# A change to a kernel

A Trainium2 kernel in raw Bass. Each change is traced through the code before it is run; then its result is given, and at the end why.

## The inputs

From the reference program:

~~~python
kernel_name = 'mk_adj_preln_d2_adj_256_10ca76'
~~~

The reference program's inputs, by name, type and shape:

~~~text
x: float32 [8, 2048, 256]
adj: int32 [2048, 2048]
L0_gnn_Wq: float32 [256, 256]
L0_gnn_bq: float32 [256]
L0_gnn_Wk: float32 [256, 256]
L0_gnn_bk: float32 [256]
L0_gnn_Wv: float32 [256, 256]
L0_gnn_bv: float32 [256]
L0_gnn_Wo: float32 [256, 256]
L0_gnn_bo: float32 [256]
L0_gnn_gamma: float32 [256]
L0_gnn_beta: float32 [256]
L1_gnn_W: float32 [4, 256, 64]
L1_gnn_a: float32 [4, 128]
~~~

## The kernel

This version passes the check below. Parts that the changes do not touch are left out, as marked.

~~~python
from contextlib import ExitStack
import concourse.bass as bass
from concourse import mybir
ALU = mybir.AluOpType
ACT = mybir.ActivationFunctionType
AX = mybir.AxisListType
F32 = mybir.dt.float32
F32R = mybir.dt.float32r
BF16 = mybir.dt.bfloat16
I32 = mybir.dt.int32
I8 = mybir.dt.int8
F8 = mybir.dt.float8e4
P = 128
F = 256
FH = F // P
N = 2048
NB = 8
H = 4
D = F // H
PAIRS = H // 2
BLK = N // P
TW = 512
T = N // TW
TB = TW // P
CHUNK = 256
KPC = CHUNK // P
# ... lines 27 to 34 left out
CPH = CH // 2
BSTEPS = T * STEPS
GPH = CPH * PAIRS
GROUPS = BSTEPS // KPC
# ... lines 39 to 43 left out
GAP, GAPG = 18, 9
MASK_AT = 15
STATS_AT = (-32, -25, -18, -11)
H_AT = (-27, -20, -13, -6)
READ_AT, INV_AT, SPLIT_AT = 2, (2, 2, 3, 3), 4
PICKS = ((5, 1), (6, 0), (6, 1), (7, 1), (8, 0), (8, 1), (9, 1), (10, 1))
RES_AT, HB_AT = 1, 4
OUT_AT, STAT2_AT, AGGR2_AT, RSQRT2_AT = 11, 12, 14, (15, 15, 16, 17)
YN_AT, AFFINE_AT = (19, 21), 28
TAILG = GROUPS + AFFINE_AT + 2
XSTATS_AT, RSQRT_AT, TURN_AT = (6, 8, 22, 24), (54, 55, 56, 57), (58, 59, 60, 61)
def ln_moments(dve, link, mv, stats, eps_var, rows, n):
    for j in range(n):
        ins = dve.bn_stats(stats[:, j, :], rows(j))
    link(ins)
    dve.memset(eps_var, 0.0)
    for j in range(n):
        ins = dve.bn_aggr(mv[:, j, :], stats[:, j, :])
    link(ins)
def ln_rsqrt(dve, link, part, y, a, eps_var, mv):
    if part == 0:
        link(dve.tensor_scalar(eps_var, mv[:, :, 1], EPS, None, ALU.add))
        link(dve.tensor_scalar(y.bitcast(I32), eps_var.bitcast(I32), -0.5, MAGIC, ALU.mult, ALU.add))
    else:
        link(dve.scalar_tensor_tensor(out=a, in0=y, scalar=-0.5, in1=y, op0=ALU.mult, op1=ALU.mult))
        link(dve.tensor_tensor(a, a, eps_var, ALU.mult))
        link(dve.scalar_tensor_tensor(out=y, in0=a, scalar=1.5, in1=y, op0=ALU.add, op1=ALU.mult))
def linker(dve, chain, before, part=None):
    count = [0 if part is None else 2 + (2 + 3 * (part - 1) if part else 0)]
    def link(ins):
        count[0] += 1
# ... lines 75 to 81 stand in the diff
        def ps(name, shape, dt=F32):
# ... lines 83 to 97 stand in the diff
        v_sb = sb("v_sb", [P, BLK, F])
        stats = sb("stats", [P, TB, 6])
        mv = sb("mv", [P, BLK, 2])
        var = sb("var", [P, BLK])
# ... lines 102 to 107 left out
        r_f = sb("r_f", [P, TW])
        r_s = sb("r_s", [P, TW], F32R)
        ctxT = sb("ctxT", [P, PAIRS, TW])
        xr = sb("xr", [P, 2, TB, F])
        hy = sb("hy", [P, 2, TB, F])
        st2 = sb("st2", [P, TB, 6])
        mv2 = sb("mv2", [P, TB, 2])
# ... lines 115 to 120 stand in the diff
        psM = ps("psM", [P, TW])
        const_in = sem("const_in")
# ... lines 123 to 126 left out
        ident_done = sem("ident_done")
        consts_done = sem("consts_done")
        pool_chain = sem("pool_chain")
        x_in = [sem(f"x_in{i}") for i in range(T)]
        ln_chain, ln2_chain = sem("ln_chain"), sem("ln2_chain")
        stats_done = sem("stats_done")
        h_done = sem("h_done")
        tr_done = sem("tr_done")
        hT_done = [sem(f"hT_done{c}") for c in range(FH)]
# ... lines 136 to 138 left out
        v_done = sem("v_done")
        qproj_done = sem("qproj_done")
        q_done = sem("q_done")
# ... lines 142 to 153 left out
        norm_done = sem("norm_done")
# ... lines 155 to 159 left out
        y_done = sem("y_done")
        stats2_done = sem("stats2_done")
# ... lines 162 to 167 stand in the diff
        STRIPS, LATE = BLK // 2, 10
        def strip_at(m):
# ... lines 170 to 172 left out
        x1_v = x1.rearrange("b (t j p) f -> b t p j f", p=P, j=TB)
        HALVES = 2 * T
# ... lines 175 to 187 left out
        def tile_at(k, off):
            t, r = divmod(k - off, 2 * GPH)
            return t - 1 if r == 0 and 1 <= t <= T else None
        def picked(k, where):
# ... lines 192 to 200 stand in the diff
            return K_AT[t - 1] + 1 if t else 0
        def tile_of(v, b, t):
            return v[b:b + 1, t:t + 1].rearrange("o q p j f -> (o q p) j f")
        block = ctx.enter_context(nc.Block())
        @block.sync
        def _(sp):
# ... lines 207 to 218 left out
            def load_residual(b, t):
                n = b * T + t
                if n >= 2:
                    sp.wait_ge(o_done, n - 1)
                else:
                    sp.wait_ge(strip_done, (T - 1) * STRIPS)
                sp.dma_start(xr[:, n % 2], tile_of(x_v, b, t)).then_inc(xr_in[n % 2], 16)
            def store(b, t):
# ... lines 227 to 232 stand in the diff
                sp.dma_start(dst, src.rearrange("(c p) n -> p c n", p=P)).then_inc(const_in, 16)
            sp.dma_start(b_q[:, :], bq).then_inc(const_in, 16)
            sp.dma_start(b_k[:, :], bk).then_inc(const_in, 16)
            for dst, src in ((b_v, bv), (b_o, bo), (g_row, gamma), (be_row, beta)):
                sp.dma_start(dst[:, :], src.partition_broadcast(P)).then_inc(const_in, 16)
# ... lines 238 to 243 stand in the diff
                        load_x(1, t)
                load_strip(m)
            load_residual(0, 0)
            load_residual(0, 1)
            for b in range(nb):
                for t in range(T):
# ... lines 250 to 261 stand in the diff
            def chain(ins):
                count[0] += 1
                ins.then_inc(pool_chain, 1)
                pool.wait_ge(pool_chain, count[0])
            chain(pool.memset(ident[:, :], 0.0))
            pool.affine_select(out=ident[:, :], in_=ident[:, :], compare_op=ALU.not_equal, fill=1.0,
                               base=0, pattern=[[-1, P]], channel_multiplier=1).then_inc(ident_done, 1)
# ... lines 269 to 359 left out
        def _(act):
# ... lines 361 to 384 left out
            def follow(b, k):
# ... lines 386 to 410 left out
                for i in range(2):
                    t = tile_at(k, YN_AT[i])
                    if t is not None:
                        n = b * T + t
                        act.wait_ge(stats2_done, n + 1)
                        for j in (2 * i, 2 * i + 1):
                            ins = act.activation(hy[:, n % 2, j, :], hy[:, n % 2, j, :], ACT.Identity,
# ... lines 418 to 423 stand in the diff
                if v in H_AT:
                    turn_h(0, H_AT.index(v))
                prepare(0, v)
                if v == MASK_AT:
                    act.wait_ge(adj_in[1], 16)
                    act.activation(mask[:, 8:16, 0:TW], stage[1], ACT.Copy,
                                   bias=-CLIP_RAW, scale=2 * CLIP_RAW).then_inc(mask_done[1], 1)
            act.wait_ge(mask_done[0], 1)
            act.wait_ge(mask_done[1], 1)
            for b in range(nb):
                for k in groups_of(b):
# ... lines 435 to 438 left out
                    if k < GROUPS:
                        for s in (2 * k, 2 * k + 1):
                            n = b * BSTEPS + s
                            act.wait_ge(clip_done, n + 1)
                            act.activation(e_sb[:, n % ES], e_sb[:, n % ES], ACT.Exp, scale=SCALE).then_inc(exp_done, 1)
                    if b + 1 < nb:
                        if k in TURN_AT:
# ... lines 446 to 451 stand in the diff
            def link(ins):
                count[0] += 1
                ins.then_inc(ln_chain, 1)
                dve.wait_ge(ln_chain, count[0])
# ... lines 456 to 557 left out
            def norm_output(b, k):
# ... lines 559 to 573 left out
                for part in range(4):
                    if tile_at(k, RSQRT2_AT[part]) is not None:
                        ln_rsqrt(dve, link2, part, rs2[:, :], tmp2[:, :], var2[:, :], mv2)
# ... lines 577 to 582 stand in the diff
                first_norms(v)
                prepare(0, v)
                if v == MASK_AT:
                    dve.wait_ge(adj_in[0], 16)
                    dve.tensor_scalar(mask[:, 0:8, 0:TW], stage[0], 2 * CLIP_RAW, -CLIP_RAW,
                                      ALU.mult, ALU.add).then_inc(mask_done[0], 1)
# ... lines 589 to 591 left out
            for b in range(nb):
                for k in groups_of(b):
# ... lines 594 to 604 left out
                        norm_output(bb, kk)
                    if b + 1 < nb:
# ... lines 607 to 612 stand in the diff
                for c in range(FH):
                    ins = pe.matmul(out, left(c), right(c), start=c == 0, stop=c == FH - 1)
                return ins
            def turn(b, t, first):
                pe.wait_ge(h_done, b * T + t + 1)
# ... lines 618 to 625 left out
            def prepare(b, v, first):
                n = b * (T * PAIRS)
                for t in range(T):
# ... lines 629 to 647 left out
                    if 0 <= j < TB // 2:
                        pe.wait_ge(k_done, n + t * PAIRS + j + 1)
                        for a in range(2):
                            nodes = slice((2 * j + a) * P, (2 * j + a + 1) * P)
                            ins = product(psS[:, 1, j, a * F:(a + 1) * F], lambda c: hT[:, t % 2, c, nodes],
                                          lambda c: w_s[:, FH + c, :])
                        ins.then_inc(vproj_done, 1)
            def scores(b, s):
# ... lines 656 to 661 stand in the diff
                if s == 1:
                    pe.wait_ge(v_done, (b + 1) * (BLK // 2))
                for i in range(2):
                    rows = slice(64 * i, 64 * i + 64)
# ... lines 666 to 680 left out
            def denominators(b, ch):
# ... lines 682 to 691 left out
                else:
                    pe.wait_ge(esum_done, q + PAIRS)
# ... lines 694 to 696 left out
                ins.then_inc(sums_done, 1)
            def broadcast(b, half, i):
# ... lines 699 to 704 stand in the diff
                    pe.wait_ge(norm_done, h * GPH + i)
                rows = slice(64 * (i % PAIRS), 64 * (i % PAIRS) + 64)
                pe.matmul(psM[:, :], pick[rows, i, :], r_s[rows, :], start=True, stop=True).then_inc(bcast_done, 1)
            def project(b, k):
                for j in range(2):
                    t = tile_at(k, OUT_AT + j)
                    if t is not None:
                        n = b * T + t
                        if j == 0:
                            pe.wait_ge(ctx_done, b * CTX + ctx_until(2 * GPH * (t + 1) - 1))
                        else:
                            pe.wait_ge(y_done, 2 * n + 1)
                        for a in range(2):
                            col = (2 * j + a) * P
                            for pair in range(PAIRS):
# ... lines 720 to 725 stand in the diff
            for v in range(GAP):
                prepare(0, v, True)
            pe.wait_ge(consts_done, 1)
            for b in range(nb):
                for k in groups_of(b):
# ... lines 731 to 747 left out
                    for bb, kk in alive(b, k):
                        project(bb, kk)
# ... lines 750 to 787 stand in the diff
        def ps(name, shape, dt=F32):
# ... lines 789 to 801 stand in the diff
        var = sb("var1", [P, BLK])
# ... lines 803 to 810 stand in the diff
        mx_p = sb("mx_p", [P, H])
# ... lines 812 to 820 stand in the diff
        rden = sb("rden", [P, 2, TB])
        o_sb = sb("o_sb", [P, BLK, F])
        em = sb("em", [P, 2, TB, F])
        xo = sb("xo", [P, TB, F])
# ... lines 825 to 858 stand in the diff
        mid_done = sem("mid_done")
        xy_done = sem("xy_done")
# ... lines 861 to 875 left out
        out_done = [sem(f"out_done{t}") for t in range(T)]
        x_v = x1.rearrange("b (t j p) f -> b t p j f", p=P, j=TB)
# ... lines 878 to 890 stand in the diff
            return [(b, (s - LN0 - at) // LN_STEP) for b, s in preparing(g)
                    if 0 <= s - LN0 - at < T * LN_STEP and (s - LN0 - at) % LN_STEP == 0]
        block = ctx.enter_context(nc.Block())
        @block.sync
        def _(sp):
# ... lines 896 to 900 left out
            def exchange_max(b):
                sp.wait_ge(mxp_done, b + 1)
                sp.dma_start(mx_d[b].rearrange("(p h) -> p h", h=H), mx_p[:, :]).then_inc(mx_out, 16)
                sp.wait_ge(mx_out, 16 * (b + 1))
                if b >= 1:
                    sp.wait_ge(d_done, b)
                sp.dma_start(mxB[:, :], mx_d[b].partition_broadcast(P)).then_inc(mx_in, 16)
            def store_ei(b):
                sp.wait_ge(eis_done, b + 1)
                for kb in range(BLK):
                    sp.dma_start(ei_d[b, :, kb * P:(kb + 1) * P], eiT[kb * H:(kb + 1) * H, :]).then_inc(ei_out, 16)
# ... lines 912 to 918 left out
            def load_xo(b, t):
                if b or t:
                    sp.wait_ge(fin_done, b * T + t)
                sp.dma_start(xo[:, :, :], tile_of(x_v, b, t)).then_inc(xo_in, 16)
# ... lines 923 to 932 stand in the diff
                for b, s in preparing(g):
                    if s == EJ_W + 1:
# ... lines 935 to 948 left out
        def _(pool):
# ... lines 950 to 961 left out
            def divide(UN):
                b, u = divmod(UN, U)
                hd, t = divmod(u, T)
# ... lines 965 to 968 left out
                pool.tensor_tensor(o_sb[:, blocks, hd * D:(hd + 1) * D], r[:, :, 0, 0:D],
                                   rden[:, UN % 2, :][:, :, None].to_broadcast([P, TB, D]), ALU.mult).then_inc(o_done, 1)
            def finish(b, t):
                rows = slice(TB * t, TB * t + TB)
# ... lines 973 to 982 stand in the diff
                if g % KCH == 3 and 0 <= (g - 7) // 4 < nb * U:
                    divide((g - 7) // 4)
# ... lines 985 to 988 left out
                for b, hd, br in weighed(g, MULT_W):
                    n = b * (2 * H) + 2 * hd + br
                    f = xf[:, br]
# ... lines 992 to 998 stand in the diff
                    n = b * (2 * H) + 2 * hd + br
                    pool.wait_ge(hi_done, n + 1)
                    pool.tensor_tensor(xf[:, br], xf[:, br], xy[:, hd % 2, br, :, 0, :], ALU.subtract).then_inc(rest_done, 1)
        @block.scalar
        def _(act):
            def signs(n, part):
                V, c = divmod(n, KCH)
                b, hd = V // SU, V % SU // TH
# ... lines 1007 to 1025 left out
            for g in range(FIRST, LAST):
                n, part = divmod(g + SIGN_LEAD, 2)
                for b, t in tile_at(g, HT_AT1):
                    act.wait_ge(tr_done, b * T + t + 1)
                    act.activation(hT[:, :, :], psP[:, :, :], ACT.Copy).then_inc(hT_done, 1)
                for i in range(2):
                    for b, t in tile_at(g, COPY_AT1[i]):
                        pair = (b * T + t) * 2 + i
# ... lines 1034 to 1040 stand in the diff
                        act.wait_ge(eiT_done, b + 1)
                        if b:
                            act.wait_ge(ei_out, 16 * BLK * b)
                        act.activation(eiT[:, :], psP[0:BLK * H, 0, 0:P], ACT.Copy).then_inc(eis_done, 1)
                    if s == EXP_W:
                        act.wait_ge(d_done, b + 1)
# ... lines 1047 to 1066 left out
        def _(dve):
            count = [0]
            def chain(ins):
                count[0] += 1
                ins.then_inc(ln_chain, 1)
                dve.wait_ge(ln_chain, count[0])
# ... lines 1073 to 1099 left out
            def low(b, hd, br):
                dve.wait_ge(mid_done, b * (2 * H) + 2 * hd + br + 1)
                mid, lo = (xy[:, hd % 2, br, :, i, :] for i in (1, 2))
                dve.tensor_tensor(lo, xf[:, br], mid, ALU.subtract).then_inc(xy_done, 1)
            def edge_terms(b):
                for i in range(2):
                    dve.wait_ge(wh_done[i], 2 * T * (b + 1))
# ... lines 1107 to 1114 stand in the diff
                dve.wait_ge(mx_in, 16 * (b + 1))
                if b:
                    dve.wait_ge(xf_done, b * (2 * H))
                if b >= 2:
                    dve.wait_ge(o_done, U * (b - 1))
                chain(dve.tensor_reduce(mx[:, :], mxB[:, :].rearrange("p (q h) -> p h q", h=H), AX.X, ALU.max))
                chain(dve.tensor_scalar(cen[:, :], mx[:, :], -SHIFT, None, ALU.add))
                cen_bc = cen[:, None, :].to_broadcast([P, BLK, H])
                dve.tensor_tensor(xq[:, 0], ejb[:, b % 2], cen_bc, ALU.subtract)
# ... lines 1124 to 1145 stand in the diff
                for b, t in tile_at(g, H_AT1):
                    norm(b, t)
                for i in range(2):
                    for b, t in tile_at(g, COPY_AT1[i]):
                        pair = (b * T + t) * 2 + i
# ... lines 1151 to 1157 stand in the diff
                        for part in range(4):
                            ln_rsqrt(dve, chain, part, rs[:, :], tmp[:, :], var[:, :], mv)
# ... lines 1160 to 1181 left out
        def _(pe):
            def work(g):
# ... lines 1184 to 1190 left out
                for j in range(TB):
# ... lines 1192 to 1194 left out
                    for k in range(KC):
                        kb = KC * c + k
                        for br, part in enumerate((pos, neg)):
                            ins = pe.matmul(psA[:, i % BANKS, br * PARTS * XW:(br + 1) * PARTS * XW],
                                            part[:, n % RING, k, tt * TW + j * P:tt * TW + (j + 1) * P],
                                            xy[:, hd % 2, br, kb].rearrange("p c e -> p (c e)"),
                                            start=kb == 0 and br == 0, stop=kb == BLK - 1, skip_group_check=True)
                    if c == KCH - 1:
# ... lines 1203 to 1210 stand in the diff
                for b, t in tile_at(g, TR_AT1):
                    pe.wait_ge(h_done, b * T + t + 1)
                    if t == 0 and b:
                        pe.wait_ge(eis_done, b)
# ... lines 1215 to 1222 left out
                for i in range(2):
                    for b, t in tile_at(g, WH_AT1[i]):
# ... lines 1225 to 1229 left out
                        for k in range(2):
                            nodes = slice((2 * i + k) * P, (2 * i + k + 1) * P)
# ... lines 1232 to 1235 left out
                for b, s in preparing(g):
                    if s == EIT_W:
                        pe.wait_ge(ei_done, b + 1)
                        for k in range(2):
                            pe.wait_ge(wh_done[k], 2 * T * (b + 1))
                        pe.transpose(psP[0:BLK * H, 0, 0:P], eis[:, :, :].rearrange("p k h -> p (k h)"), ident[:, :])\
# ... lines 1242 to 1250 stand in the diff
    from concourse.bass_utils import run_bass_kernel_spmd
    given = {k: np.asarray(v) for k, v in inputs.items()}
# ... lines 1253 to 1265 left out
        args.append(nc.dram_tensor(name, v.shape, mybir.dt.from_np(v.dtype), kind="ExternalInput").ap())
# ... lines 1267 to 1270 left out
~~~

## The check

Each version is built for the chip and then run in the instruction-level simulator with its race detector on. The run must end, and the outputs must be finite and agree with the reference within bounds. A version can fail by a data race, a semaphore race, a deadlock, NaN or inf, wrong values, a read of memory that it has not written, or a refusal by the build. The simulator fills memory that was never written with NaN and refuses most reads of bytes that still belong to an earlier tile.

## Change 1, to the kernel above

~~~diff
--- before.py
+++ after.py
@@ -75,7 +75,74 @@
         ins.then_inc(chain, 1)
         dve.wait_ge(chain, before + count[0])
     return link
-def layer0(nc, mask, x, adjT, wqT, wkT, wvT, woT, bq, bk, bv, bo, gamma, beta, x1, nb):
+W1 = D + 2
+XW = D + 1
+PARTS = 3
+KC = 4
+KCH = BLK // KC
+TT = 2
+TH = T // TT
+SW = TT * TW
+SU = H * TH
+U = SU * TT
+SLOTS = U * KCH
+RING = 2 * KCH
+BANKS = 6
+ALPHA = 0.2
+SHIFT = 60.0
+EDGE = 0x40
+SIGN_LEAD = 10
+MASK_LEAD = 8
+LN0, LN_STEP = -8, 12
+H_AT1, TR_AT1, HT_AT1, WH_AT1, COPY_AT1 = 1, 3, 5, (7, 11), (9, 13)
+RS_W = 41
+EJ_W = 42
+EIT_W, EIC_W = 43, 44
+CEN_W, EXP_W, XQV_W = 46, 47, 48
+MULT_W = (48, 1, 14, 30)
+HI_W = (51, 3, 18, 34)
+REST_W = (52, 4, 19, 35)
+MID_W = (54, 6, 21, 37)
+LO_W = (55, 7, 22, 38)
+ELU_W = tuple(SLOTS - 6 + KCH * t for t in range(T))
+PREP_FROM = -20
+GAPX = 8
+NORM1_AT, TURN1_AT, WH1_AT = (6, 10, 14, 18), (18, 19, 23, 27), (19, 23, 27, 31)
+RS1_AT, EJ1_AT, EIT1_AT, CEN1_AT, EXP1_AT, XQV1_AT = (6, 7, 8, 9), 22, 35, 38, 40, 41
+WALL_AT = 2
+class Between:
+    def __init__(self, nc, ctx, nb):
+        def sb(name, shape, dt=F32):
+            return ctx.enter_context(nc.sbuf_tensor(name, shape, dt))
+        def sem(name):
+            return ctx.enter_context(nc.semaphore(name))
+        self.mask = sb("mask", [P, BLK, N], I8)
+        self.ident = sb("ident", [P, P])
+        self.w_all = sb("w_all", [P, FH, H, W1])
+        self.wh0 = sb("wh0", [P, BLK, H, W1])
+        self.ejb = sb("ejb", [P, 2, BLK, H])
+        self.xq = sb("xq", [P, 2, BLK, H])
+        self.xqv = sb("xqv", [P, 2, BLK, H])
+        self.cq = sb("cq", [P, 2, 2, BLK, H])
+        self.ei_d = nc.dram_tensor("ei_between", [nb, H, N], F32).ap()
+        self.mx_d = nc.dram_tensor("max_between", [nb, P * H], F32).ap()
+        self.x_in = [sem(f"x1_in{i}") for i in range(2)]
+        self.h_done = sem("h1_done")
+        self.tr_done = sem("tr1_done")
+        self.hT_done = sem("hT1_done")
+        self.wh_proj = sem("wh_proj")
+        self.wh_done = [sem(f"wh_done{i}") for i in range(2)]
+        self.ei_done = sem("ei_done")
+        self.mxp_done = sem("mxp_done")
+        self.mx_out = sem("mx_out")
+        self.mx_in = sem("mx_in")
+        self.eiT_done = sem("eiT_done")
+        self.eis_done = sem("eis_done")
+        self.ei_out = sem("ei_out")
+        self.d_done = sem("d_done")
+        self.q_done = sem("q1_done")
+        self.xqv_done = sem("xqv_done")
+def layer0(nc, two, x, adjT, wqT, wkT, wvT, woT, bq, bk, bv, bo, gamma, beta, w, a1, a2, x1, nb):
     with ExitStack() as ctx:
         def sb(name, shape, dt=F32):
             return ctx.enter_context(nc.sbuf_tensor(name, shape, dt))
@@ -83,15 +150,15 @@
             return ctx.enter_context(nc.psum_tensor(name, shape, dt))
         def sem(name):
             return ctx.enter_context(nc.semaphore(name))
+        mask, ident, w_all, wh, ejb, xq, xqv, cq = (two.mask, two.ident, two.w_all, two.wh0, two.ejb, two.xq, two.xqv, two.cq)
         w_s = sb("w_s", [P, 3 * FH, F])
         w_o = sb("w_o", [P, FH, F])
         b_q, b_k = sb("b_q", [P, PAIRS]), sb("b_k", [P, PAIRS])
         b_v, b_o, g_row, be_row = (sb(n, [P, F]) for n in ("b_v", "b_o", "g_row", "be_row"))
-        ident = sb("ident", [P, P])
         hot = sb("hot", [P, CPH, 32])
         lo_rows = sb("lo_rows", [P, 1])
         pick = sb("pick", [P, GPH, P], F32R)
-        xin = sb("xin", [P, T, TB, F])
+        xin = wh[:, :, :, :].rearrange("p k h e -> p (k h e)")[:, 0:BLK * F].rearrange("p (t j f) -> p t j f", t=T, j=TB)
         hT = sb("hT", [P, 2, FH, TW])
         qT = sb("qT", [P, PAIRS, N])
         kT = sb("kT", [P, PAIRS, N])
@@ -115,6 +182,15 @@
         rs2, nmr2 = sb("rs2", [P, TB]), sb("nmr2", [P, TB])
         tmp2 = sb("tmp2", [P, TB])
         var2 = sb("var2", [P, TB])
+        edge = sb("edge", [P, 4], I8)
+        mv1 = sb("mv_ahead", [P, BLK, 2])
+        rs1, tmp1, var1 = (sb(n, [P, BLK]) for n in ("rs_ahead", "tmp_ahead", "var_ahead"))
+        eis = sb("eis_ahead", [P, BLK, H])
+        mx_p, mx, cen = (sb(n, [P, H]) for n in ("mxp_ahead", "mx_ahead", "cen_ahead"))
+        mxB, eiT = hT[:, 0, 0, :], hT[0:BLK * H, 0, 1, 0:P]
+        adj_w, edge_w = mask[:, :, :].bitcast(I32), edge[:, :].bitcast(I32)
+        a_rows = r_f[:, :].rearrange("p (i h d) -> p i h d", i=2, h=H)
+        wa = ctxT[:, 1, 0:F].rearrange("p (h d) -> p h d", h=H)
         psS = ps("psS", [P, 2, 2, TW])
         psN = ps("psN", [P, PAIRS, TW])
         psD = ps("psD", [P, TW])
@@ -162,6 +238,13 @@
         yn_done = sem("yn_done")
         o_done = sem("o_done")
         x1_out = [sem(f"x1_out{i}") for i in range(2)]
+        w_in, w_chain = sem("w_in"), sem("w_chain")
+        edge_done = sem("edge_done")
+        x1_in, h1_done, tr1_done, hT1_done = two.x_in, two.h_done, two.tr_done, two.hT_done
+        wh_proj, wh_done, ei_done, mxp_done, mx_out, mx_in = (two.wh_proj, two.wh_done, two.ei_done, two.mxp_done,
+                                                             two.mx_out, two.mx_in)
+        eiT_done, eis_done, ei_out, d_done, q1_done, xqv_done = (two.eiT_done, two.eis_done, two.ei_out, two.d_done,
+                                                                two.q_done, two.xqv_done)
         stage = [e_sb[:, 0:4, :, :].rearrange("p s a w -> p (s a) w").bitcast(I32), num[:, 0:8, :].bitcast(I32)]
         adj_v = adjT.rearrange("(k p) n -> p k n", p=P)
         strip = [xr[:, i].rearrange("p j f -> p (j f)").bitcast(I32).rearrange("p (k w) -> p k w", k=2) for i in range(2)]
@@ -192,9 +275,12 @@
             return [(half_at(k, off), i) for i, (off, at) in enumerate(PICKS)
                     if at == where and half_at(k, off) is not None]
         def alive(b, k):
-            return [(b, k)] + ([(b - 1, k + GROUPS + GAPG)] if b and k + GROUPS + GAPG < TAILG else [])
+            before = k + GROUPS + gap(b - 1)
+            return [(b, k)] + ([(b - 1, before)] if b and before < TAILG else [])
+        def gap(b):
+            return GAPG + (GAPX if b == nb - 2 else 0)
         def groups_of(b):
-            return range(GROUPS + GAPG if b + 1 < nb else TAILG)
+            return range(GROUPS + gap(b) if b + 1 < nb else TAILG)
         def turned(t):
             return psN if t else psS[:, 0]
         def turned_at(t):
@@ -227,6 +313,15 @@
                 n = b * T + t
                 sp.wait_ge(o_done, n + 1)
                 sp.dma_start(tile_of(x1_v, b, t), hy[:, n % 2]).then_inc(x1_out[n % 2], 16)
+            def exchange_max():
+                sp.wait_ge(mxp_done, 1)
+                sp.dma_start(two.mx_d[0].rearrange("(p h) -> p h", h=H), mx_p[:, :]).then_inc(mx_out, 16)
+                sp.wait_ge(mx_out, 16)
+                sp.dma_start(mxB, two.mx_d[0].partition_broadcast(P)).then_inc(mx_in, 16)
+            def store_ei():
+                sp.wait_ge(eis_done, 1)
+                for kb in range(BLK):
+                    sp.dma_start(two.ei_d[0, :, kb * P:(kb + 1) * P], eiT[kb * H:(kb + 1) * H, :]).then_inc(ei_out, 16)
             load_x(0, 0)
             load_x(0, 1)
             for dst, src in ((w_s[:, 0:2], wkT), (w_s[:, 2:4], wvT), (w_s[:, 4:6], wqT), (w_o[:, :, :], woT)):
@@ -238,6 +333,10 @@
             load_x(0, 2)
             load_x(0, 3)
             load_adjacency()
+            for c in range(FH):
+                sp.dma_start(w_all[:, c, :, 0:D], w[c * P:(c + 1) * P, :, :]).then_inc(w_in, 16)
+            sp.dma_start(a_rows[:, 0], a1.partition_broadcast(P)).then_inc(w_in, 16)
+            sp.dma_start(a_rows[:, 1], a2.partition_broadcast(P)).then_inc(w_in, 16)
             for m in range((T - 1) * STRIPS):
                 if m == (T - 1) * STRIPS - LATE and nb > 1:
                     for t in range(T):
@@ -250,12 +349,22 @@
                     if t == T - 2 and b + 2 < nb:
                         for u in range(T):
                             load_x(b + 2, u)
+                    if t == T - 2 and b + 2 == nb:
+                        for i in range(2):
+                            sp.wait_ge(x1_out[i], T // 2 * 16)
+                        for u in range(T):
+                            sp.wait_ge(tr_done, (nb - 1) * T + u + 1)
+                            sp.dma_start(xin[:, u], tile_of(x1_v, 0, u)).then_inc(x1_in[u % 2], 16)
+                    if t == 0 and b + 1 == nb:
+                        exchange_max()
+                        store_ei()
                     store(b, t)
                     n = b * T + t + 2
                     if n < nb * T:
                         load_residual(n // T, n % T)
             for i in range(2):
                 sp.wait_ge(x1_out[i], nb * T // 2 * 16)
+            sp.wait_ge(ei_out, 16 * BLK)
         @block.gpsimd
         def _(pool):
             count = [0]
@@ -418,6 +527,26 @@
                                                  bias=nmr2[:, j:j + 1], scale=rs2[:, j:j + 1])
                         if i:
                             ins.then_inc(yn_done, 1)
+            def second_layer(v):
+                for t in range(T):
+                    if v == TURN1_AT[t] + (1 if t else 0):
+                        act.wait_ge(tr1_done, t + 1)
+                        act.activation(hT[:, t % 2], psN[:, :, :], ACT.Copy).then_inc(hT1_done, 1)
+                    for i in range(2):
+                        if v == WH1_AT[t] + 1 + i:
+                            act.wait_ge(wh_proj, 2 * t + i + 1)
+                            act.activation(wh[:, TB * t + 2 * i].rearrange("p h e -> p (h e)"),
+                                           psS[:, i, 0, 0:H * W1], ACT.Copy).then_inc(wh_done[0], 1)
+            def second_layer_terms(k):
+                if k == EIT1_AT:
+                    act.wait_ge(eiT_done, 1)
+                    act.activation(eiT, psM[0:BLK * H, 0:P], ACT.Copy).then_inc(eis_done, 1)
+                if k == EXP1_AT:
+                    act.wait_ge(d_done, 1)
+                    act.activation(xq[:, 1], xq[:, 0], ACT.Exp, scale=ALPHA)
+                    act.activation(xq[:, 0], xq[:, 0], ACT.Exp)
+                    act.activation(cq[:, 0, 0], cq[:, 0, 0], ACT.Exp, scale=1.0 - ALPHA)
+                    act.activation(cq[:, 0, 1], cq[:, 0, 1], ACT.Exp, scale=ALPHA - 1.0).then_inc(q1_done, 1)
             for v in range(-STEPS, GAP):
                 if v == K_AT[0]:
                     act.wait_ge(const_in, 16 * NCONST)
@@ -446,6 +575,10 @@
                             turn_h(b + 1, TURN_AT.index(k))
                         for v in (2 * (k - GROUPS), 2 * (k - GROUPS) + 1):
                             prepare(b + 1, v)
+                            if b + 2 == nb:
+                                second_layer(v)
+                    else:
+                        second_layer_terms(k)
         @block.vector
         def _(dve):
             count, count2 = [0], [0]
@@ -577,6 +710,54 @@
                         if part == 3:
                             dve.scalar_tensor_tensor(out=nmr2[:, :], in0=mv2[:, :, 0], scalar=-1.0, in1=rs2[:, :],
                                                      op0=ALU.mult, op1=ALU.mult).then_inc(stats2_done, 1)
+            def weights():
+                dve.wait_ge(w_in, 64)
+                wlink = linker(dve, w_chain, 0)
+                for c in range(FH):
+                    for part in range(2):
+                        wlink(dve.tensor_tensor(wa, w_all[:, c, :, 0:D], a_rows[:, part], ALU.mult))
+                        wlink(dve.tensor_reduce(w_all[:, c, :, D + part], wa, AX.X, ALU.add))
+            def second_layer(v):
+                for t in range(T):
+                    if v == NORM1_AT[t]:
+                        dve.wait_ge(x1_in[t % 2], 16 * (t // 2 + 1))
+                        ln_moments(dve, link, mv1[:, TB * t:TB * t + TB], stats, tmp1[:, 0:TB], lambda j: xin[:, t, j, :], TB)
+                        for j in range(TB):
+                            ins = dve.tensor_scalar(xin[:, t, j, :], xin[:, t, j, :], mv1[:, TB * t + j, 0:1], 0.0,
+                                                    ALU.subtract, ALU.max)
+                        ins.then_inc(h1_done, 1)
+                    for i in range(2):
+                        if v == WH1_AT[t] + 1 + i:
+                            dve.wait_ge(wh_proj, 2 * t + i + 1)
+                            dve.tensor_copy(wh[:, TB * t + 2 * i + 1].rearrange("p h e -> p (h e)"),
+                                            psS[:, i, 1, 0:H * W1]).then_inc(wh_done[1], 1)
+            def second_layer_terms(k):
+                if k in RS1_AT:
+                    ln_rsqrt(dve, link, RS1_AT.index(k), rs1[:, :], tmp1[:, :], var1[:, :], mv1)
+                if k == EJ1_AT:
+                    dve.wait_ge(wh_done[0], 2 * T)
+                    rows = rs1[:, :, None].to_broadcast([P, BLK, H])
+                    dve.tensor_tensor(eis[:, :, :], wh[:, :, :, D], rows, ALU.mult).then_inc(ei_done, 1)
+                    link(dve.tensor_tensor(ejb[:, 0], wh[:, :, :, D + 1], rows, ALU.mult))
+                    dve.tensor_reduce(mx_p[:, :], ejb[:, 0].rearrange("p k h -> p h k"), AX.X, ALU.max).then_inc(mxp_done, 1)
+                if k == CEN1_AT:
+                    dve.wait_ge(mx_in, 16)
+                    link(dve.tensor_reduce(mx[:, :], mxB.rearrange("p (q h) -> p h q", h=H), AX.X, ALU.max))
+                    link(dve.tensor_scalar(cen[:, :], mx[:, :], -SHIFT, None, ALU.add))
+                    cen_bc = cen[:, None, :].to_broadcast([P, BLK, H])
+                    dve.tensor_tensor(xq[:, 0], ejb[:, 0], cen_bc, ALU.subtract)
+                    link(dve.tensor_tensor(cq[:, 0, 1], eis[:, :, :], cen_bc, ALU.add))
+                    link(dve.tensor_scalar(cq[:, 0, 0], cq[:, 0, 1], 0.0, None, ALU.min))
+                    dve.tensor_scalar(cq[:, 0, 1], cq[:, 0, 1], 0.0, None, ALU.max).then_inc(d_done, 1)
+                if k == XQV1_AT:
+                    dve.wait_ge(q1_done, 1)
+                    dve.tensor_tensor(xqv[:, :, :, :], xq[:, :, :, :],
+                                      rs1[:, None, :, None].to_broadcast([P, 2, BLK, H]), ALU.mult).then_inc(xqv_done, 1)
+            def one_bit_masks():
+                dve.wait_ge(edge_done, 1)
+                for k in range(0, BLK, 4):
+                    dve.tensor_tensor(adj_w[:, k:k + 4], adj_w[:, k:k + 4],
+                                      edge_w[:, :, None].to_broadcast([P, 4, N // 4]), ALU.bitwise_and)
             for v in range(-STEPS, GAP):
                 if v == K_AT[0]:
                     dve.wait_ge(const_in, 16 * NCONST)
@@ -607,6 +788,14 @@
                         next_norms(b + 1, k)
                         for v in (2 * (k - GROUPS), 2 * (k - GROUPS) + 1):
                             prepare(b + 1, v)
+                            if b + 2 == nb:
+                                second_layer(v)
+                    else:
+                        second_layer_terms(k)
+                    if b == 0 and k == WALL_AT:
+                        weights()
+            dve.memset(edge[:, :], EDGE).then_inc(edge_done, 1)
+            one_bit_masks()
         @block.tensor
         def _(pe):
             def product(out, left, right):
@@ -656,6 +845,9 @@
                 t, (kb, pair) = s // STEPS, place(s)
                 if s >= 2:
                     pe.wait_ge(clip_done, b * BSTEPS + s - 1)
+                if s == 0 and b == nb - 1:
+                    for i in range(2):
+                        pe.wait_ge(wh_done[i], 2 * T)
                 if s == 0:
                     pe.wait_ge(k_done, (b + 1) * (T * PAIRS))
                     pe.wait_ge(q_done, (b + 1) * (T * PAIRS))
@@ -699,6 +891,8 @@
                 h = b * HALVES + half
                 if i == 0:
                     pe.wait_ge(r_done, h + 1)
+                if i == 0 and b == nb - 1 and B_OF_HALF[half] > EIT1_AT >= B_OF_HALF[half] - GPH:
+                    pe.wait_ge(eis_done, 1)
                 if i == 0 and h >= 2 and h % 2 == 0:
                     pe.wait_ge(y_done, h)
                 elif h or i:
@@ -720,6 +914,38 @@
                                 ins = pe.matmul(psM[:, a * F:(a + 1) * F], ctxT[:, pair, col:col + P],
                                                 w_o[:, pair, :], start=pair == 0, stop=pair == PAIRS - 1)
                         ins.then_inc(oproj_done, 1)
+            B_OF_HALF = [GPH * (half + 1) + PICKS[0][0] for half in range(HALVES)]
+            def second_layer(v):
+                for t in range(T):
+                    for i in range(2):
+                        if v == WH1_AT[t] + i:
+                            if i == 0:
+                                pe.wait_ge(hT1_done, t + 1)
+                            if t:
+                                for k in range(2):
+                                    pe.wait_ge(wh_done[k], 2 * (t - 1) + i + 1)
+                            elif i:
+                                pe.wait_ge(v_done, nb * (BLK // 2))
+                            else:
+                                pe.wait_ge(q_done, nb * (T * PAIRS))
+                            for k in range(2):
+                                nodes = slice((2 * i + k) * P, (2 * i + k + 1) * P)
+                                ins = product(psS[:, i, k, 0:H * W1], lambda c: hT[:, t % 2, c, nodes],
+                                              lambda c: w_all[:, c].rearrange("p h e -> p (h e)"))
+                            ins.then_inc(wh_proj, 1)
+                for t in range(T):
+                    if v == TURN1_AT[t]:
+                        pe.wait_ge(h1_done, t + 1)
+                        for c in range(FH):
+                            for j in range(TB):
+                                ins = pe.transpose(psN[:, c, j * P:(j + 1) * P], xin[:, t, j, c * P:(c + 1) * P], ident[:, :])
+                        ins.then_inc(tr1_done, 1)
+            def second_layer_terms(k):
+                if k == EIT1_AT:
+                    pe.wait_ge(ei_done, 1)
+                    pe.wait_ge(norm_done, (nb - 1) * GROUPS + EIT1_AT // GPH * GPH - GPH)
+                    pe.transpose(psM[0:BLK * H, 0:P], eis[:, :, :].rearrange("p k h -> p (k h)"), ident[:, :])\
+                      .then_inc(eiT_done, 1)
             pe.wait_ge(ident_done, 1)
             turn(0, 0, True)
             pe.wait_ge(const_in, 16 * NCONST)
@@ -750,38 +976,11 @@
                     if b + 1 < nb:
                         for v in (2 * (k - GROUPS), 2 * (k - GROUPS) + 1):
                             prepare(b + 1, v, False)
-W1 = D + 2
-XW = D + 1
-PARTS = 3
-KC = 4
-KCH = BLK // KC
-TT = 2
-TH = T // TT
-SW = TT * TW
-SU = H * TH
-U = SU * TT
-SLOTS = U * KCH
-RING = 2 * KCH
-BANKS = 6
-ALPHA = 0.2
-SHIFT = 60.0
-EDGE = 0x40
-SIGN_LEAD = 10
-MASK_LEAD = 8
-LN0, LN_STEP = -8, 12
-H_AT1, TR_AT1, HT_AT1, WH_AT1, COPY_AT1 = 1, 3, 5, (7, 11), (9, 13)
-RS_W = 41
-EJ_W = 42
-EIT_W, EIC_W = 43, 44
-CEN_W, EXP_W, XQV_W = 46, 47, 48
-MULT_W = (48, 1, 14, 30)
-HI_W = (51, 3, 18, 34)
-REST_W = (52, 4, 19, 35)
-MID_W = (54, 6, 21, 37)
-LO_W = (55, 7, 22, 38)
-ELU_W = tuple(SLOTS - 6 + KCH * t for t in range(T))
-PREP_FROM = -20
-def layer1(nc, mask, x1, w, a1, a2, out, nb):
+                            if b + 2 == nb:
+                                second_layer(v)
+                    else:
+                        second_layer_terms(k)
+def layer1(nc, two, x1, out, nb):
     with ExitStack() as ctx:
         def sb(name, shape, dt=F32):
             return ctx.enter_context(nc.sbuf_tensor(name, shape, dt))
@@ -789,13 +988,10 @@
             return ctx.enter_context(nc.psum_tensor(name, shape, dt))
         def sem(name):
             return ctx.enter_context(nc.semaphore(name))
-        ei_d = nc.dram_tensor("ei_between", [nb, H, N], F32).ap()
-        mx_d = nc.dram_tensor("max_between", [nb, P * H], F32).ap()
+        mask, ident, w_all, ejb, xq, xqv, cq = two.mask, two.ident, two.w_all, two.ejb, two.xq, two.xqv, two.cq
+        ei_d, mx_d = two.ei_d, two.mx_d
         ring_s = sb("ring_s", [P, RING, KC, SW], I8)
         ring_p = sb("ring_p", [P, RING, KC, SW], I8)
-        edge = sb("edge", [P, 4], I8)
-        w_all = sb("w_all", [P, FH, H, W1])
-        ident = sb("ident1", [P, P])
         xin = sb("xin1", [P, 2, TB, F])
         stats = sb("stats1", [P, TB, 6])
         mv = sb("mv1", [P, BLK, 2])
@@ -803,8 +999,7 @@
         rs = sb("rs1", [P, BLK])
         tmp = sb("tmp1", [P, BLK])
         hT = sb("hT1", [P, FH, TW])
-        wh = sb("wh", [P, 2, BLK, H, W1])
-        ejb = sb("ejb", [P, 2, BLK, H])
+        whs = (two.wh0, sb("wh1", [P, BLK, H, W1]))
         eis = sb("eis", [P, BLK, H])
         eiT = sb("eiT", [BLK * H, P])
         eiB = sb("eiB", [P, 2, SW])
@@ -812,9 +1007,6 @@
         mxB = sb("mxB", [P, P * H])
         mx = sb("mx", [P, H])
         cen = sb("cen", [P, H])
-        xq = sb("xq", [P, 2, BLK, H])
-        xqv = sb("xqv", [P, 2, BLK, H])
-        cq = sb("cq", [P, 2, 2, BLK, H])
         xf = sb("xf", [P, 2, BLK, XW])
         xy = sb("xy", [P, 2, 2, BLK, PARTS, XW], BF16)
         red = sb("red", [P, 2, TB, 2, XW])
@@ -825,34 +1017,27 @@
         pos, neg = ring_p[:, :, :, :].bitcast(F8), ring_s[:, :, :, :].bitcast(F8)
         pos_w, neg_w = ring_p[:, :, :, :].bitcast(I32), ring_s[:, :, :, :].bitcast(I32)
         adj_w = mask[:, :, :].bitcast(I32)
-        edge_w = edge[:, :].bitcast(I32)
         psP = ps("psP", [P, 2, TW])
         psA = ps("psA", [P, BANKS, TW])
-        const_in = sem("const1_in")
-        edge_done = sem("edge_done")
-        adj_done = sem("adj1_done")
-        ident_done = sem("ident1_done")
-        w_chain = sem("w1_chain")
-        w_done = sem("w1_done")
-        x_in = [sem(f"x1_in{i}") for i in range(2)]
+        x_in = two.x_in
         ln_chain = sem("ln1_chain")
-        h_done = sem("h1_done")
-        tr_done = sem("tr1_done")
-        hT_done = sem("hT1_done")
-        wh_proj = sem("wh_proj")
-        wh_done = [sem(f"wh_done{i}") for i in range(2)]
-        ei_done = sem("ei_done")
-        mxp_done = sem("mxp_done")
-        mx_out = sem("mx_out")
-        mx_in = sem("mx_in")
+        h_done = two.h_done
+        tr_done = two.tr_done
+        hT_done = two.hT_done
+        wh_proj = two.wh_proj
+        wh_done = two.wh_done
+        ei_done = two.ei_done
+        mxp_done = two.mxp_done
+        mx_out = two.mx_out
+        mx_in = two.mx_in
         mx_chain = sem("mx_chain")
-        eiT_done = sem("eiT_done")
-        eis_done = sem("eis_done")
-        ei_out = sem("ei_out")
+        eiT_done = two.eiT_done
+        eis_done = two.eis_done
+        ei_out = two.ei_out
         ei_in = [sem(f"ei_in{i}") for i in range(2)]
-        d_done = sem("d_done")
-        q_done = sem("q_done")
-        xqv_done = sem("xqv_done")
+        d_done = two.d_done
+        q_done = two.q_done
+        xqv_done = two.xqv_done
         xf_done = sem("xf_done")
         hi_done = sem("hi1_done")
         rest_done = sem("rest_done")
@@ -878,13 +1063,13 @@
         out_v = out.rearrange("b (t j p) f -> b t p j f", p=P, j=TB)
         def tile_of(v, b, t):
             return v[b:b + 1, t:t + 1].rearrange("o q p j f -> (o q p) j f")
-        FIRST, LAST = PREP_FROM - SLOTS, nb * SLOTS + 24
+        FIRST, LAST = MULT_W[0] - SLOTS - 1, nb * SLOTS + 24
         def preparing(g):
-            return [(b, g - SLOTS * (b - 1)) for b in range(nb) if PREP_FROM <= g - SLOTS * (b - 1) < SLOTS]
+            return [(b, g - SLOTS * (b - 1)) for b in range(1, nb) if PREP_FROM <= g - SLOTS * (b - 1) < SLOTS]
         def own(g):
             return [(b, g - SLOTS * b) for b in range(nb) if 0 <= g - SLOTS * b < SLOTS + 24]
         def weighed(g, at):
-            found = [(b, 0, s - at[0]) for b, s in preparing(g)]
+            found = [(b, 0, s - at[0]) for b, s in [(0, g + SLOTS)] + preparing(g)]
             found += [(b, hd, s - at[hd]) for b, s in own(g) for hd in range(1, H)]
             return [(b, hd, br) for b, hd, br in found if br in (0, 1)]
         def tile_at(g, at):
@@ -923,10 +1108,6 @@
             def store(b, t):
                 sp.wait_ge(fin_done, b * T + t + 1)
                 sp.dma_start(tile_of(out_v, b, t), o_sb[:, TB * t:TB * t + TB, :]).then_inc(out_done[t], 16)
-            for c in range(FH):
-                sp.dma_start(w_all[:, c, :, 0:D], w[c * P:(c + 1) * P, :, :]).then_inc(const_in, 16)
-            sp.dma_start(xf[:, 0, 0:H, 0:D], a1.partition_broadcast(P)).then_inc(const_in, 16)
-            sp.dma_start(xf[:, 0, H:2 * H, 0:D], a2.partition_broadcast(P)).then_inc(const_in, 16)
             for g in range(FIRST, LAST):
                 for b, t in tile_at(g, -6):
                     load_x(b, t)
@@ -973,10 +1154,6 @@
                 pool.wait_ge(elu_done, b * T + t + 1)
                 pool.wait_ge(xo_in, 16 * (b * T + t + 1))
                 pool.tensor_tensor(o_sb[:, rows, :], em[:, t % 2], xo[:, :, :], ALU.add).then_inc(fin_done, 1)
-            pool.memset(ident[:, :], 0.0).then_inc(ident_done, 1)
-            pool.wait_ge(ident_done, 1)
-            pool.affine_select(out=ident[:, :], in_=ident[:, :], compare_op=ALU.not_equal, fill=1.0,
-                               base=0, pattern=[[-1, P]], channel_multiplier=1).then_inc(ident_done, 1)
             for g in range(FIRST, LAST):
                 if g % KCH == 0 and 0 <= (g - 4) // 4 < nb * U:
                     mix((g - 4) // 4)
@@ -992,7 +1169,7 @@
                     pool.wait_ge(xqv_done, b + 1)
                     if n >= 2:
                         pool.wait_ge(xy_done, n - 1)
-                    pool.tensor_tensor(f[:, :, 0:D], wh[:, b % 2, :, hd, 0:D],
+                    pool.tensor_tensor(f[:, :, 0:D], whs[b % 2][:, :, hd, 0:D],
                                        xqv[:, br, :, hd][:, :, None].to_broadcast([P, BLK, D]), ALU.mult)
                     pool.tensor_copy(f[:, :, D:XW], xq[:, br, :, hd][:, :, None]).then_inc(xf_done, 1)
                 for b, hd, br in weighed(g, REST_W):
@@ -1034,7 +1211,7 @@
                         act.wait_ge(wh_proj, pair + 1)
                         if t == 0 and i == 0 and b >= 2:
                             act.wait_ge(xf_done, (b - 1) * (2 * H))
-                        act.activation(wh[:, b % 2, TB * t + 2 * i].rearrange("p h e -> p (h e)"),
+                        act.activation(whs[b % 2][:, TB * t + 2 * i].rearrange("p h e -> p (h e)"),
                                        psP[:, 0, 0:H * W1], ACT.Copy).then_inc(wh_done[0], 1)
                 for b, s in preparing(g):
                     if s == EIC_W:
@@ -1107,8 +1284,8 @@
                 if b >= 2:
                     dve.wait_ge(sign_done, SU * KCH * (b - 1))
                 rows = rs[:, :, None].to_broadcast([P, BLK, H])
-                dve.tensor_tensor(eis[:, :, :], wh[:, b % 2, :, :, D], rows, ALU.mult).then_inc(ei_done, 1)
-                chain(dve.tensor_tensor(ejb[:, b % 2], wh[:, b % 2, :, :, D + 1], rows, ALU.mult))
+                dve.tensor_tensor(eis[:, :, :], whs[b % 2][:, :, :, D], rows, ALU.mult).then_inc(ei_done, 1)
+                chain(dve.tensor_tensor(ejb[:, b % 2], whs[b % 2][:, :, :, D + 1], rows, ALU.mult))
                 dve.wait_ge(ei_done, b + 1)
                 dve.tensor_reduce(mx_p[:, :], ejb[:, b % 2].rearrange("p k h -> p h k"), AX.X, ALU.max).then_inc(mxp_done, 1)
             def centre(b):
@@ -1124,22 +1301,6 @@
                 chain(dve.tensor_tensor(cq[:, b % 2, 1], eis[:, :, :], cen_bc, ALU.add))
                 chain(dve.tensor_scalar(cq[:, b % 2, 0], cq[:, b % 2, 1], 0.0, None, ALU.min))
                 dve.tensor_scalar(cq[:, b % 2, 1], cq[:, b % 2, 1], 0.0, None, ALU.max).then_inc(d_done, 1)
-            dve.memset(edge[:, :], EDGE).then_inc(edge_done, 1)
-            dve.wait_ge(edge_done, 1)
-            for k in range(0, BLK, 4):
-                ins = dve.tensor_tensor(adj_w[:, k:k + 4], adj_w[:, k:k + 4],
-                                        edge_w[:, :, None].to_broadcast([P, 4, N // 4]), ALU.bitwise_and)
-            ins.then_inc(adj_done, 1)
-            dve.wait_ge(const_in, 64)
-            link = linker(dve, w_chain, 0)
-            for c in range(FH):
-                for part in range(2):
-                    link(dve.tensor_tensor(xf[:, 1, 0:H, 0:D], w_all[:, c, :, 0:D],
-                                           xf[:, 0, part * H:part * H + H, 0:D], ALU.mult))
-                    ins = dve.tensor_reduce(w_all[:, c, :, D + part], xf[:, 1, 0:H, 0:D], AX.X, ALU.add)
-                    link(ins)
-            dve.wait_ge(adj_done, 1)
-            dve.memset(var[:, :], 0.0).then_inc(w_done, 1)
             for g in range(FIRST, LAST):
                 if g % 2 == 0 and 0 <= (g + MASK_LEAD) // 2 < nb * SU * KCH:
                     piece((g + MASK_LEAD) // 2)
@@ -1151,7 +1312,7 @@
                         dve.wait_ge(wh_proj, pair + 1)
                         if t == 0 and i == 0 and b >= 2:
                             dve.wait_ge(xf_done, (b - 1) * (2 * H))
-                        dve.tensor_copy(wh[:, b % 2, TB * t + 2 * i + 1].rearrange("p h e -> p (h e)"),
+                        dve.tensor_copy(whs[b % 2][:, TB * t + 2 * i + 1].rearrange("p h e -> p (h e)"),
                                         psP[:, 1, 0:H * W1]).then_inc(wh_done[1], 1)
                 for b, s in preparing(g):
                     if s == RS_W:
@@ -1203,8 +1364,6 @@
                         ins.then_inc(acc_done, 1)
                 if tt == 1 and c < KCH - 1:
                     ins.then_inc(piece_free, 1)
-            pe.wait_ge(ident_done, 2)
-            pe.wait_ge(w_done, 1)
             for g in range(FIRST, LAST):
                 if 0 <= g < nb * SLOTS:
                     work(g)
@@ -1242,9 +1401,10 @@
                           .then_inc(eiT_done, 1)
 def build(nc, x, adjT, wqT, wkT, wvT, woT, bq, bk, bv, bo, gamma, beta, w, a1, a2, out):
     x1 = nc.dram_tensor("x_between", [NB, N, F], F32).ap()
-    with nc.sbuf_tensor("mask", [P, BLK, N], I8) as mask:
-        layer0(nc, mask, x, adjT, wqT, wkT, wvT, woT, bq, bk, bv, bo, gamma, beta, x1, NB)
-        layer1(nc, mask, x1, w, a1, a2, out, NB)
+    with ExitStack() as ctx:
+        two = Between(nc, ctx, NB)
+        layer0(nc, two, x, adjT, wqT, wkT, wvT, woT, bq, bk, bv, bo, gamma, beta, w, a1, a2, x1, NB)
+        layer1(nc, two, x1, out, NB)
 def kernel(**inputs):
     import numpy as np
     import concourse.bacc as bacc
~~~

### Trace

**Step 1. The diff, hunk by hunk.**
- The layer-1 constants move up. New ones appear: GAPX=8, NORM1_AT, TURN1_AT, WH1_AT, RS1_AT, EJ1_AT and others.
- `Between` owns mask, ident, w_all, wh0, ejb, xq, xqv, cq, two DRAM scratch tensors and about twenty semaphores shared by both layers.
- layer0: `xin` becomes a view of wh0. New small tiles are added; mxB and eiT lie in hT, a_rows in r_f, and wa in ctxT.
- `gap(b)` lengthens batch nb-2 by 8 groups.
- SP gains the loads of w, a1, a2, the x1 reload into `xin` on `x1_in[u % 2]`, exchange_max and store_ei.
- ACT, DVE and PE gain `second_layer` and `second_layer_terms`. DVE also gains `weights` and the one-bit masks.
- layer1 loses its weights, ident and edge setup and the preparation of batch 0. FIRST becomes MULT_W[0]-SLOTS-1, and wh becomes `whs`.

**Step 2. Weights.** Four DMAs increment w_in, 4·16=64, and `dve.wait_ge(w_in, 64)` asks for the full total. a_rows is 2·4·64=512 floats, exactly r_f. DVE runs this at b=0, k=2. The first `PICKS` broadcast falls at k=13, after DVE's clips for later steps, so neither r_f nor ctxT should be in use yet. The lines that write ctxT are left out. Each operation is linked, so the reuse of wa is ordered.

**Step 3. Does wh overwrite an xin tile still needed?** A wh block is 264 floats and an xin tile is 1024. Block 3 covers 792..1055 and reaches tile 1 (from 1024). DVE writes block 3 after `wh_proj` ≥ 2. PE issues that matmul at v=20, after transposing tile 1 at v=19, and the Trainium skill's TensorE page states that matmuls complete in program order. Block 7 (1848..2111) reaches tile 2: matmul v=24, transpose v=23. Block 11 (2904..3167) reaches tile 3: matmul v=28, transpose v=27. All three are ordered.

**Step 4. PSUM and hT in the second layer.** For t≥1, `pe.wait_ge(wh_done[k], 2 * (t - 1) + i + 1)` frees psS[:, i, k]. For t=0, q_done and v_done do. At v=19, 23 and 27 the WH part runs before the turn and waits hT1_done for the previous tile, so psN is free. ACT writes hT[:, 0] for t=2 after tr1_done 3 (v=23), behind PE's reads at v=19 and 20. The last v is 2·16+1=33, which covers WH1_AT[3]+2=33. `scores` for the last batch waits wh_done 8 on both semaphores, and each receives eight. Where PE first issues those scores is left out.

**Step 5. eiT through psM at k=35.** norm_done must reach 7·64+32-8=472, the three halves broadcast by k=34. Half 2 waited for y_done at k=29, so the projection of tile 0 is evacuated. Half 3 broadcasts at k=37, where 37 > 35 >= 29 makes PE wait eis_done. Closed.

**Step 6. SP progress.** Before store(7,0), SP runs exchange_max (k=22) and store_ei (k=35). The store needs tile 0 near k=16+28=44. store(6,3) is near k=92-81=11. No cycle appears. At b=6, t=2, SP waits x1_out ≥ 32. Stores 0..3 are long past, so the DRAM read is behind its writes.

**Step 7. The x1 reload semaphores.** SP runs, for u=0..3, `sp.wait_ge(tr_done, (nb - 1) * T + u + 1)` and then the DMA with `.then_inc(x1_in[u % 2], 16)`. The values are 29, 30, 31, 32. Tiles 0 and 2 share x1_in[0], and tiles 1 and 3 share x1_in[1].

DVE runs `dve.wait_ge(x1_in[t % 2], 16 * (t // 2 + 1))`: 16 for tile 0 at v=6, 16 for tile 1 at v=10, 32 for tile 2 at v=14, 32 for tile 3 at v=18.

Must tile 0 have landed, or been consumed, before SP issues tile 2? SP does not wait x1_in. It waits only tr_done=31, PE's transpose of batch 7's tile 2. That transpose reads the old `xin` and belongs to layer 0's preparation; it needs h_done and layer-0 evacuations. No printed line makes it need h1_done or DVE's use of the reloaded tile 0. The reload has four distinct slots, so slot reuse gives no backpressure between u=0 and u=2 either.

The Trainium skill's DMA page warns of this pattern. Sixteen engines finish independently, and two DMAs in flight on one semaphore let a wait pass before the first has landed. Tile 0 may give 15 and tile 2 one, and `>= 16` passes with part of tile 0 stale.

**Step 8. Could a hidden edge close it?** K_AT is left out. For t≥1 the evacuation of tile t's transposes stands at K_AT[t-1]+1, and batch 7's preparation fits in v<18. For an ordering, PE's turn of tile 2 would have to depend on something DVE issues after its second_layer(6). In DVE's loop `prepare(b + 1, v)` precedes `second_layer(v)`. The turn of tile 2 needs the evacuation of tile 1's transposes, which precedes tile 1's projections. If the four tiles share 18 steps evenly, that evacuation lies before v=6. For tiles 1 and 3 the same question stands: the turn of tile 3 against DVE's v=10. Nothing printed closes either. By contrast, layer 0's first loads use one semaphore per tile, `x_in = [sem(f"x_in{i}") for i in range(T)]`.

**Step 9. Remaining places.** The shared counts on entry to layer1 match batch 1: x1_in two DMAs each, h_done 4, wh_proj 8, wh_done 8, ei_out 256. FIRST=48-64-1=-17. Batch 0's products fall at g=-16 and -15, batch 1's load at s=-14, signs at -10, all inside. The lead of the eiB load is left out. `one_bit_masks` has no completion increment, and the next reader is DVE in the next Block; the ordering rests on the Block's exit, which is not printed. layer0 grows by several KiB, and its total cannot be formed because ES and num are left out.

**Step 10. Weighing.** Aliasing, PSUM reuse and cross-layer counts close. The reload's semaphores do not: two loads may be in flight on x1_in[0] when DVE waits for 16. The forecast is a semaphore race there, met in batch 6's gap, before any later doubt. A pass remains possible if left-out lines order tile 2's transpose after DVE's use of tile 0.

Verdict before the run: it fails with a semaphore race (chance of passing: 36 in 100).

### Result

The version failed with a semaphore race.

~~~text
SemaphoreRace: DVE (I-15497) waits for semaphore $100 x1_in0 >= 16, which can be met by SP (I-285) (incremented it to 16) and also by SP (I-289) (incremented it to 32): on hardware the wait may pass after either.
~~~

## Trying a fix

Step 7 found this: I-285 and I-289 are SP's reloads u=0 and u=2, both on x1_in[0], and DVE's I-15497 waits for 16. SP must have the first count of 16 before it issues the second reload; tiles 1 and 3 need the same.

~~~diff
--- before.py
+++ after.py
@@ -355,4 +355,6 @@
                         for u in range(T):
                             sp.wait_ge(tr_done, (nb - 1) * T + u + 1)
+                            if u >= 2:
+                                sp.wait_ge(x1_in[u % 2], 16 * (u // 2))
                             sp.dma_start(xin[:, u], tile_of(x1_v, 0, u)).then_inc(x1_in[u % 2], 16)
                     if t == 0 and b + 1 == nb:
~~~

The increment to 32 now follows the full count of 16, for both pairs of tiles, so it is ordered after what DVE's wait counts. Both totals stay 32, which layer1 relies on. The new wait depends only on a DMA already issued, so it adds no cycle. A second fault may have been hidden, most likely in the aliased tiles, in `one_bit_masks` or in layer1's opening, where lines are left out. Chance of passing: 77 in 100.

The patched version passed the check.

The pass confirms that an SP wait for the first count on each of `x1_in[0]` and `x1_in[1]` is enough for the check; the patched version was not run on a chip. The patch cures the fault. It gives up the overlap of tile 2's reload with tile 0's and of tile 3's with tile 1's, and keeps the rest of the change. Tiles 1 and 3 were not tested alone.

## Why change 1 failed

The message holds the rule: the increments that meet a wait must not be joined by another that may come first and fill the count. An increment that the wait did not count is safe when it is ordered after the wait, or after the increments that the wait counted. The Trainium skill's DMA page gives the reason: a later DMA's engine completions can fill the count. Before the change, layer 0 loaded each `xin` tile on its own semaphore. On a chip, by that page, DVE could normalise a partly landed tile 0; not run.

The trace in hindsight. The forecast of the trace was right. Step 7 decided it, and its "Tile 0 may give 15 and tile 2 one" is the skill page's arithmetic.

Step 8 rested on left-out lines: `K_AT` is not printed, and "If the four tiles share 18 steps evenly" is a guess. The message settles that doubt for tiles 0 and 2: no hidden edge orders the later increment. For tiles 1 and 3 the message is silent, though the patched version treats them alike. Steps 2, 4 and 9 also name left-out lines (the `ctxT` writers, the last scores, the Block's exit, the space total). The patched version keeps those lines and passed, so the check does not object to them.

To carry over. When several loads share a semaphore and a wait asks for the count of the earlier ones alone, check that each later load's increment is ordered, directly or through other waits, after that wait or after the full count that it asks for, even if each load has its own destination slot.
